# A change to a kernel

A Trainium2 kernel in raw Bass. Each change is traced through the code before it is run; then its result is given, and at the end why.

## The inputs

From the reference program:

~~~python
kernel_name = 'mk_decoder_preln_d1_seqx_r8_259a26'
~~~

The reference program's inputs, by name, type and shape:

~~~text
x: float32 [32, 64, 256]
ctx_2048: float32 [32, 64, 256]
L0_attn_Wq: float32 [256, 256]
L0_attn_Wk: float32 [256, 256]
L0_attn_Wv: float32 [256, 256]
L0_attn_Wo: float32 [256, 256]
L0_xattn_Wq: float32 [256, 256]
L0_xattn_bq: float32 [256]
L0_xattn_Wkv: float32 [256, 512]
L0_xattn_bkv: float32 [512]
L0_xattn_Wp: float32 [256, 256]
L0_xattn_bp: float32 [256]
L0_ffn_gate: float32 [8, 256]
L0_ffn_expert_bias: float32 [8]
L0_ffn_w1: float32 [8, 128, 256]
L0_ffn_w2: float32 [8, 256, 128]
L0_ffn_w3: float32 [8, 128, 256]
L0_ffn_shared_w1: float32 [128, 256]
L0_ffn_shared_w2: float32 [256, 128]
L0_ffn_shared_w3: float32 [128, 256]
~~~

## The kernel

This version passes the check below. Parts that the changes do not touch are left out, as marked.

~~~python
from contextlib import ExitStack
import numpy as np
import concourse.bass as bass
from concourse import mybir
F32 = mybir.dt.float32
BF16 = mybir.dt.bfloat16
F16 = mybir.dt.float16
U16 = mybir.dt.uint16
I32 = mybir.dt.int32
ALU = mybir.AluOpType
ACT = mybir.ActivationFunctionType
AX = mybir.AxisListType
P = 128
D = 256
C = D // P
# ... lines 16 to 18 left out
E = 8
EG = 4
F = 128
# ... lines 22 to 25 left out
HALF = NTOK // 2
RING = 4
# ... lines 28 to 34 stand in the diff
LN255 = float(np.log(255.0))
MAGIC = 1.5 * 2.0 ** 23
FLOOR = 1e-8
MARK = 3e38
UNIT = 2.0 ** -24
class Tile:
    def __init__(self, idx):
        self.idx, self.par = idx, idx % 2
# ... lines 43 to 46 left out
    def exists(self):
        return 0 <= self.idx < T
    def count(self, n, extra=0):
        return self.idx * n + extra
    def due(self, n, extra=0):
        return self.idx * n + extra if self.idx * n + extra > 0 else None
# ... lines 53 to 73 left out
def layer_kernel(nc, a):
    with ExitStack() as ctx:
        def sb(name, shape, dt=F32):
            return ctx.enter_context(nc.sbuf_tensor(name, shape, dt))
        def sem(name):
            return ctx.enter_context(nc.semaphore(name))
        ident = sb("ident", [P, P])
        ident_bf = sb("ident_bf", [P, P], BF16)
        ident_f16 = sb("ident_f16", [P, P], F16)
        rope_cos = sb("rope_cos", [P, HD])
# ... lines 84 to 90 stand in the diff
        b_xq = sb("b_xq", [1, D])
# ... lines 92 to 97 left out
        w_gate = sb("w_gate", [P, C, E])
        b_expert = sb("b_expert", [P, E])
        w_s1 = sb("w_s1", [P, C, F])
        w_s3 = sb("w_s3", [P, C, F])
# ... lines 102 to 128 left out
        x_in = sb("x_in", [P, 2, D])
        x_one = sb("x_one", [P, 2, D])
        x_two = sb("x_two", [P, D])
        x_out = sb("x_out", [P, D])
        stats = sb("stats", [P, 3, 6])
        mean_var = sb("mean_var", [P, 3, 2])
        var_eps = sb("var_eps", [P, 3])
        rstd = sb("rstd", [P, 3])
        shift = sb("shift", [P, 3])
        normed = sb("normed", [P, 3, D])
        normed_t = sb("normed_t", [P, 3, C, P])
# ... lines 140 to 156 left out
        sum_wide = sb("sum_wide", [P, D])
# ... lines 158 to 171 stand in the diff
        shared_h = sb("shared_h", [F, P])
        tanh = early[:, 0:2 * D].rearrange("p (e q) -> p e q", e=EG)
        expert_h = early[:, 2 * D:4 * D].bitcast(BF16).rearrange("p (e q) -> p e q", e=E)
# ... lines 175 to 178 left out
        def own_bank(t):
            return bank[5 if t.idx < 2 else 7]
# ... lines 181 to 186 left out
        ps_score = ctx.enter_context(nc.psum_tensor("ps_score", [P, 2, 2, KEYS], F32))
        ps_pv = ctx.enter_context(nc.psum_tensor("ps_pv", [P, 512], F32))
        bank = {n: ctx.enter_context(nc.psum_tensor(f"ps_{n}", [P, 512], F32)) for n in (5, 6, 7)}
# ... lines 190 to 196 left out
        w_loaded = sem("w_loaded")
# ... lines 198 to 227 left out
        ln_shifted = [sem(f"ln_shifted{i}") for i in range(3)]
        ln_scaled = [sem(f"ln_scaled{i}") for i in range(3)]
        ln_done = [sem(f"ln_done{i}") for i in range(3)]
        ln_turned = [sem(f"ln_turned{i}") for i in range(3)]
        ln_kept = [sem(f"ln_kept{i}") for i in range(3)]
        qkv_made = sem("qkv_made")
# ... lines 234 to 245 left out
        one_done = sem("one_done")
# ... lines 247 to 252 left out
        sum_spread = sem("sum_spread")
# ... lines 254 to 257 left out
        two_done = sem("two_done")
        gate_made = sem("gate_made")
# ... lines 260 to 269 stand in the diff
        hidden_tanhed = sem("hidden_tanhed")
# ... lines 271 to 274 left out
        settled = sem("settled")
        def over(ap, n):
            return ap.unsqueeze(2).to_broadcast([P, ap.shape[1], n])
        block = ctx.enter_context(nc.Block())
        @block.sync
        def _(sp):
            def load_x(t):
                if (due := (t + -1).due(1)) is not None:
                    sp.wait_ge(one_done, due)
                    sp.sem_inc(settled, 1)
                sp.dma_start(x_in[:, t.par, :], a["x"][bass.ds(t.idx, 1)].rearrange("o p d -> (o p) d")
                             ).then_inc(x_loaded[t.par], 16)
            load_x(Tile(0))
            for buf, name in ((ident, "ident"), (w_qkv, "w_qkv"), (rope_cos, "rope_cos"), (rope_sin, "rope_sin")):
                sp.dma_start(buf[:], a[name]).then_inc(qkv_loaded, 16)
            for buf, name in ((w_kv, "w_kv"), (b_k, "b_k"), (b_v, "b_v")):
                sp.dma_start(buf[:], a[name]).then_inc(kv_loaded, 16)
            for q in range(T // 4):
# ... lines 293 to 299 stand in the diff
            for n, name in enumerate(("w_1", "w_3", "w_2")):
                if n > 0:
                    sp.wait_ge(stage_cast, n)
                sp.dma_start(w_stage, a[name]).then_inc(stage_loaded, 16)
            def store(t):
                sp.wait_ge(out_done, t.count(1, 1))
                sp.sem_inc(settled, 1)
                sp.dma_start(a["out"][bass.ds(t.idx, 1)].rearrange("o p d -> (o p) d"), x_out[:]
                             ).then_inc(stored, 16)
            def turn(h, t):
                n = t.count(H, h)
                sp.wait_ge(prob_ready, n + 1)
                sp.sem_inc(settled, 1)
                if n == 0:
                    sp.wait_ge(v_turned, T // 4)
                    sp.sem_inc(settled, 1)
                if n == 2:
                    sp.wait_ge(stage_cast, 3)
                    sp.sem_inc(settled, 1)
                if (due := t.due(H, h - KEPT + 1)) is not None:
# ... lines 320 to 332 stand in the diff
            sp.wait_ge(stored, 16 * T)
        @block.gpsimd
        def _(pool):
# ... lines 336 to 338 left out
            pool.wait_ge(const_made, 2)
# ... lines 340 to 346 stand in the diff
                    ).then_inc(ln_scaled[kind], 1)
                pool.wait_ge(ln_scaled[kind], t.count(2, 1))
                pool.sem_inc(settled, 1)
                pool.tensor_tensor(rstd[:, kind:kind + 1], var_eps[:, kind:kind + 1], minus_half[:],
# ... lines 351 to 370 stand in the diff
                pool.tensor_tensor(hs[:], hs[:], over(hs_max[:], H), ALU.subtract).then_inc(hs_shift, 1)
            def norm_ho(t):
# ... lines 373 to 379 left out
                pool.tensor_tensor(ho_n[:], ho[:], over(hs_inv[:], HD), ALU.mult).then_inc(ho_done, 1)
            def spread_sums(t):
# ... lines 382 to 386 left out
                for c in range(C):
# ... lines 388 to 448 stand in the diff
                if (due := t.due(8)) is not None:
# ... lines 450 to 452 left out
                sn = rope_sin[:].rearrange("p (i j) -> p i j", j=2).unsqueeze(1).to_broadcast([P, 2 * H, HD // 2, 2])
                for j in range(2):
                    pool.tensor_tensor(out[:, :, :, j], sw[:, :, :, 1 - j], sn[:, :, :, j], ALU.mult
                        ).then_inc(rope_done, 1)
                pool.tensor_tensor(qk_rot[:], qk[:], rope_cos[:].unsqueeze(1).to_broadcast([P, 2 * H, HD]),
                                   ALU.mult).then_inc(rope_done, 1)
                pool.wait_ge(rope_done, t.count(4, 3))
                pool.sem_inc(settled, 1)
                pool.tensor_tensor(qk_rot[:], qk_rot[:], qk_sin[:], ALU.add).then_inc(rope_done, 1)
            def multiply(i, t, a_, b_):
# ... lines 463 to 465 left out
                pool.tensor_tensor(product[:, i % 2], a_, b_, ALU.mult).then_inc(multiplied, 1)
# ... lines 467 to 498 left out
            def body(t):
# ... lines 500 to 522 left out
                if a.exists():
# ... lines 524 to 528 left out
                    score_products(2, a)
# ... lines 530 to 548 stand in the diff
                    fold(G, a)
# ... lines 550 to 594 left out
        def _(act):
# ... lines 596 to 639 left out
            def ln_apply(kind, t):
                act.wait_ge(ln_shifted[kind], t.count(1, 1))
                if kind > 0:
                    act.wait_ge((one_done, two_done)[kind - 1], t.count(1, 1))
                if (due := t.due(1)) is not None:
                    act.wait_ge(ln_turned[kind], due)
                x = (x_in[:, t.par, :], x_one[:, t.par, :], x_two[:])[kind]
                act.activation(normed[:, kind, :], x, ACT.Identity, bias=shift[:, kind:kind + 1],
                               scale=rstd[:, kind:kind + 1]).then_inc(ln_done[kind], 1)
            def ln_keep(kind, t):
# ... lines 650 to 658 stand in the diff
                if i == 0:
                    if (due := t.due(4)) is not None:
                        act.wait_ge(rope_done, due)
                    act.copy(qk[:].rearrange("p h d -> p (h d)"), bank[6][:, :]).then_inc(qkv_kept, 1)
                else:
                    if (due := t.due(8)) is not None:
                        act.wait_ge(multiplied, due)
                    act.copy(v_tok[:].rearrange("p d h -> p h d"), heads(own_bank(t)[:, 0:D])).then_inc(qkv_kept, 1)
            def head_exp(t):
# ... lines 668 to 672 left out
                act.activation(hs_exp[:], hs[:], ACT.Exp, scale=HD ** -0.5).then_inc(hs_exped, 1)
# ... lines 674 to 715 left out
            def keep_xo(t):
# ... lines 717 to 719 left out
                act.copy(xo_raw[:].rearrange("p c q -> p (c q)"), ps_pv[:, 0:D]).then_inc(xo_kept, 1)
            def keep_one(t):
# ... lines 722 to 724 left out
                act.copy(x_one[:, t.par, :], one_bank(t)[:, 0:D]).then_inc(one_done, 1)
            def keep_two(t):
                act.wait_ge(ln_stat[2], t.count(2, 1))
                if (due := t.due(1)) is not None:
                    act.wait_ge(out_done, due)
# ... lines 730 to 736 stand in the diff
                act.wait_ge(shared_made, t.count(1, 1))
# ... lines 738 to 749 stand in the diff
                    act.wait_ge(hidden_chain, due)
                act.activation(tanh[:].rearrange("p e q -> p (e q)"), bank[(5, 7)[i]][:, :], ACT.Tanh, scale=0.5
                               ).then_inc(hidden_tanhed, 1)
            def body(t):
                a, n, m, o = t + 2, t + 1, t + -1, t + -2
# ... lines 755 to 762 stand in the diff
                        head_exp(n)
                    if h >= TURN and t.exists() and not by_dma(h - TURN):
# ... lines 765 to 776 stand in the diff
                        gate_tanhs(m)
                    if a.exists() and h == 6:
                        keep_qkv(1, a)
                    if a.exists() and h == 4 + behind:
# ... lines 781 to 783 left out
                    if n.exists() and h == 7 + late:
# ... lines 785 to 790 stand in the diff
                        shared_tanhs(m)
                    if t.exists():
# ... lines 793 to 805 stand in the diff
            act.wait_ge(kv_loaded, 16 * 3)
# ... lines 807 to 813 stand in the diff
                if u == 7:
                    keep_qkv(0, second)
                    keep_qkv(1, second)
# ... lines 817 to 824 stand in the diff
            keep_values(2)
# ... lines 826 to 828 left out
        def _(dve):
            def quantise_keys(u):
# ... lines 831 to 841 left out
                dve.tensor_tensor(kp, kp, over(k_inv[:], HD), ALU.mult).then_inc(k_chain, 1)
# ... lines 843 to 854 left out
            def low_part_of_keys(u):
# ... lines 856 to 858 left out
                dve.tensor_tensor(k_parts[:, r, :, :, 2, :].rearrange("p a h d -> p (a h) d"), kp,
                                  k_parts[:, r, :, :, 1, :].rearrange("p a h d -> p (a h) d"),
                                  ALU.subtract).then_inc(k_split, 1)
# ... lines 862 to 873 left out
            def value_maxima(c):
                dve.wait_ge(vt_kept, T // 4 * (c + 1))
# ... lines 876 to 882 stand in the diff
                dve.reciprocal(v_inv[:], v_scale[:]).then_inc(v_chain, 1)
                dve.wait_ge(v_chain, 4)
                for c in range(C):
                    dve.tensor_scalar(v_t[:, c, :], v_t[:, c, :], v_inv[:, c:c + 1], MAGIC, ALU.mult, ALU.add
                                      ).then_inc(v_chain, 1)
            def round_values():
                for c in range(C):
                    dve.wait_ge(v_chain, 5 + c)
                    dve.tensor_scalar(v_tq[:, c, :], v_t[:, c, :], MAGIC, None, ALU.subtract).then_inc(v_chain, 1)
# ... lines 892 to 980 left out
            def cross_sum(t):
# ... lines 982 to 984 left out
                dve.reciprocal(sum_inv[:], prob_sum[:, t.par, :]).then_inc(sum_inverted, 1)
            def cross_norm(t):
                dve.wait_ge(sum_turned, t.count(1, 1))
                dve.wait_ge(xo_kept, t.count(1, 1))
                if (due := t.due(1)) is not None:
# ... lines 990 to 1019 stand in the diff
                dve.wait_ge(chain, t.count(n, at + 1))
                dve.scalar_tensor_tensor(out=out, in0=th, scalar=0.5, in1=second, op0=ALU.mult, op1=ALU.mult
                                         ).then_inc(chain, 1)
            def shared_hidden(t):
# ... lines 1024 to 1026 left out
                silu_mul(t, shared_chain, 2, 0, shared_h[:], shared_tanh[:], bank[7][:, 0:P],
                         bank[7][:, P:2 * P])
            def expert_hidden(i, t):
                dve.wait_ge(hidden_tanhed, t.count(2, i + 1))
                dve.wait_ge(hidden_made, t.count(4, 2 * i + 2))
# ... lines 1032 to 1043 left out
            def loaded(t):
                dve.wait_ge(x_loaded[t.par], t.pairs(16, 16))
            def body(t):
                a, n, m, o = t + 2, t + 1, t + -1, t + -2
                late = 2 if t.starts() else 0
                behind = late // 2
                for h in range(H):
# ... lines 1051 to 1058 left out
                    if n.exists() and h == 13 + late:
                        largest_query(n)
# ... lines 1061 to 1067 stand in the diff
                    if n.exists() and not t.starts() and h == 6:
                        reduce_values(1, n)
# ... lines 1070 to 1092 left out
                    if a.exists() and h == 0:
                        loaded(a)
                        ln_gather(0, x_in[:, a.par, :], a)
                    if m.exists() and h == 11:
                        shared_hidden(m)
                    if n.exists() and h == 8 + late:
# ... lines 1099 to 1114 stand in the diff
            first, second = Tile(0), Tile(1)
            loaded(first)
            ln_gather(0, x_in[:, 0, :], first)
            ln_combine(0, first)
            dve.memset(routed_both[:].bitcast(F32), 0.0).then_inc(rows_set, 1)
# ... lines 1120 to 1153 left out
        def _(pe):
            def product_chunks(out, lhs, rhs, start=True, stop=True):
                for c in range(C):
                    mm = pe.matmul(out, lhs[c], rhs[c], start=start and c == 0, stop=stop and c == C - 1)
                return mm
            def turn_two(out, src):
                for c in range(C):
                    mm = pe.transpose(out[:, P * c:P * c + P], src[:, P * c:P * c + P], ident[:])
                return mm
            pe.wait_ge(qkv_loaded, 16 * 4)
            def key_product(u):
                if u - 2 > 0:
                    pe.wait_ge(k_split, u - 2)
                for i in range(2):
# ... lines 1168 to 1171 left out
                    mm = pe.matmul(o, ones_row[:], b_k[:], start=False, stop=True)
# ... lines 1173 to 1180 left out
            def turn_keys(t):
# ... lines 1182 to 1185 left out
                for j in range(H // 2):
                    mm = pe.transpose(ps_pv[:, :].bitcast(BF16)[:, P * j:P * j + P],
# ... lines 1188 to 1199 left out
            def turn_values(w):
# ... lines 1201 to 1204 left out
                for i in range(4):
                    for c in range(C):
                        t = 4 * w + i
                        mm = pe.transpose(out[:, D * i + P * c:D * i + P * c + P], v_tq[:, c, P * t:P * t + P],
# ... lines 1209 to 1218 left out
            def queries_or_keys(i, t):
                if (due := (t + -3).due(1)) is not None:
                    pe.wait_ge(out_done, due)
                if (due := t.due(2)) is not None:
                    pe.wait_ge(qkv_kept, due)
                pe.wait_ge(ln_kept[0], t.count(1, 1))
                mm = product_chunks(bank[6][:, D * i:D * i + D], [normed_t[:, 0, c, :] for c in range(C)],
                                    [w_qkv[:, c, D * i:D * i + D] for c in range(C)])
                if i == 1:
                    mm.then_inc(qkv_made, 1)
            def own_values(c, t):
                pe.wait_ge(ln_kept[0], t.count(1, 1))
                mm = pe.matmul(own_bank(t)[:, 0:D], normed_t[:, 0, c, :], w_qkv[:, c, 2 * D:3 * D], start=c == 0,
# ... lines 1232 to 1254 left out
            def q_turn(t):
                pe.wait_ge(q_chain, t.count(5, 5))
                for j in range(H // 2):
                    mm = pe.transpose(bank_bf[5][:, P * j:P * j + P],
# ... lines 1259 to 1267 left out
            def scores(h, i, t):
# ... lines 1269 to 1272 left out
                for b in range(2):
                    k0 = HALF * i + KEYS * b
                    mm = pe.matmul(ps_score[:, score_slot(n, i), b, :], queries[:, t.par, h // 2, h % 2, :],
                                   keys[:, h // 2, k0:k0 + KEYS], start=True, stop=True)
                mm.then_inc(score_made, 1)
            def turn(h, t):
# ... lines 1279 to 1282 left out
                for i in range(T):
                    mm = pe.transpose(out[:, P * i:P * i + P], prob[:, h % RING, P * i:P * i + P], ident_f16[:])
                mm.then_inc(turn_made, 1)
            def times_values(h, t):
# ... lines 1287 to 1297 left out
                for i in range(T):
                    for j in range(G):
                        mm = pe.matmul(out[j], beside_zeros(values, i, h + j), prob_t[:, t.count(H, h + j) % KEPT, i, :],
                                       start=(i == 0 and first), stop=(i == T - 1 and last))
                        if i == T - 1:
# ... lines 1303 to 1308 stand in the diff
            def xo_project(t):
# ... lines 1310 to 1314 left out
                pe.wait_ge(one_done, t.count(1, 1))
                out = bank[6][:, 0:D]
# ... lines 1317 to 1319 left out
            def gate_and_shared(i, t):
                xt = [normed_t[:, 2, c, :] for c in range(C)]
                if i == 0:
                    pe.wait_ge(ln_kept[2], t.count(1, 1))
                    product_chunks(bank[5][:, 0:E], xt, [w_gate[:, c, :] for c in range(C)]).then_inc(gate_made, 1)
                    if (t + 2).exists():
                        pe.wait_ge(one_done, (t + 2).count(1, 1))
# ... lines 1327 to 1347 stand in the diff
                    if (t + 2).exists():
                        pe.wait_ge(q_kept, (t + 2).count(2, 2))
                if i == 1 and j == 1:
                    pe.wait_ge(hidden_chain, t.count(4, 2))
                w = (w_1, w_3)[j]
                for e in range(EG):
                    mm = product_chunks(bank[b][:, P * e:P * e + P], [w[:, EG * i + e, c, :] for c in range(C)],
                                        [routed_t[:, EG * i + e, c, :] for c in range(C)])
                mm.then_inc(hidden_made, 1)
            def experts_out(t):
                pe.wait_ge(shared_chain, t.count(2, 2))
# ... lines 1359 to 1361 left out
                for e in range(E):
                    if e == EG:
                        pe.wait_ge(hidden_chain, t.count(4, 4))
                    mm = pe.matmul(out, expert_h[:, e, :], w_2[:, e, :], start=False, stop=(e == E - 1))
                mm.then_inc(moe_made, 1)
            def body(t):
                a, n, m, o = t + 2, t + 1, t + -1, t + -2
                late = 2 if t.starts() else 0
                behind = late // 2
                for h in range(H):
# ... lines 1372 to 1380 stand in the diff
                    if n.exists() and h == 12 + late:
                        ln_turn(1, n)
                    if m.exists() and h == 4:
# ... lines 1384 to 1390 stand in the diff
                    if n.exists() and h == 8 + late:
# ... lines 1392 to 1404 left out
                    if n.exists() and h == 13 + late:
                        q_turn(n)
                    if m.exists() and h == 10:
# ... lines 1408 to 1425 stand in the diff
                        times_values(0, t)
                    if n.exists() and h == 8 + late:
                        ho_project(n)
                    if h >= TURN and t.exists() and not by_dma(h - TURN):
                        turn(h - TURN, t)
                    if h < TURN and m.exists() and not by_dma(h - TURN):
# ... lines 1432 to 1439 stand in the diff
            ln_turn(0, first)
            queries_or_keys(0, first)
            queries_or_keys(1, first)
# ... lines 1443 to 1447 left out
            for u in range(T // 2 + 2):
# ... lines 1449 to 1455 stand in the diff
                    ln_turn(1, first)
# ... lines 1457 to 1460 left out
                if u == 6:
                    queries_or_keys(0, second)
                    queries_or_keys(1, second)
# ... lines 1464 to 1471 left out
def kernel(x, ctx_2048, L0_attn_Wq, L0_attn_Wk, L0_attn_Wv, L0_attn_Wo, L0_xattn_Wq, L0_xattn_bq,
# ... lines 1473 to 1488 left out
    arrays = {
# ... lines 1490 to 1500 left out
        "w_gate": chunked(np.asarray(L0_ffn_gate).T),
        "b_expert": np.broadcast_to(np.asarray(L0_ffn_expert_bias).reshape(1, E), (P, E)),
        "w_1": experts_in(L0_ffn_w1),
        "w_3": experts_in(L0_ffn_w3),
        "w_2": np.asarray(L0_ffn_w2).transpose(2, 0, 1),
        "w_s1": chunked(np.asarray(L0_ffn_shared_w1).T),
        "w_s3": chunked(np.asarray(L0_ffn_shared_w3).T),
        "w_s2": np.asarray(L0_ffn_shared_w2).T,
# ... lines 1509 to 1515 stand in the diff
    aps = {n: nc.dram_tensor(f"in_{n}", v.shape, F32, kind="ExternalInput").ap() for n, v in arrays.items()}
# ... lines 1517 to 1520 left out
~~~

## The check

Each version is built for the chip and then run in the instruction-level simulator with its race detector on. The run must end, and the outputs must be finite and agree with the reference within bounds. A version can fail by a data race, a semaphore race, a deadlock, NaN or inf, wrong values, a read of memory that it has not written, or a refusal by the build. The simulator fills memory that was never written with NaN and refuses most reads of bytes that still belong to an earlier tile.

## Change 1, to the kernel above

~~~diff
--- before.py
+++ after.py
@@ -28,7 +28,6 @@
 KEPT = 6
 LAG = 6
 TURN = 2
-POOL_NORMS = (0, 1, 2)
 BY_DMA = tuple(range(H))
 EPS = 1e-5
 FOLDED = (1, 2, 5, 6, 9, 10, 13, 14)
@@ -84,7 +83,6 @@
         rope_sin = sb("rope_sin", [P, HD])
         ones_row = sb("ones_row", [1, P])
         minus_half = sb("minus_half", [P, 1])
-        earlier = sb("earlier", [P, E, E])
         w_qkv = sb("w_qkv", [P, C, 3 * D])
         w_o = sb("w_o", [P, C, D])
         w_xq = sb("w_xq", [P, C, D])
@@ -158,14 +156,10 @@
         xo_raw = sb("xo_raw", [P, C, P])
         xo_t = sb("xo_t", [P, C, P])
         gate_tanh = sb("gate_tanh", [P, E])
-        gate = sb("gate", [P, 3, E])
-        ahead = sb("ahead", [P, E, E])
-        beats = sb("beats", [P, E, E])
-        ties = sb("ties", [P, E, E])
+        gate = sb("gate", [P, 4, E])
         routed_gate = sb("routed_gate", [P, E])
-        last_gate = sb("last_gate", [P, 4, E])
         routed_both = sb("routed_both", [P, 2, E * D], BF16)
-        gate_wide = routed_both[:, 0, :].bitcast(F32).rearrange("p (e q) -> p e q", e=E)
+        routed_tok = routed_both[:, 0, :].rearrange("p (e d) -> p e d", e=E)
         routed_t = routed_both[:, 1, :].rearrange("p (e c q) -> p e c q", e=E, c=C)
         k_parts = routed_both[:].rearrange("p r (a h b d) -> p r a h b d", a=2, h=H, b=4)
         shared_tanh = sb("shared_tanh", [F, P])
@@ -260,10 +254,8 @@
         shared_made = sem("shared_made")
         gate_tanhed = sem("gate_tanhed")
         gate_chain = sem("gate_chain")
-        last_chain = sem("last_chain")
-        gate_spread = sem("gate_spread")
-        gate_kept = sem("gate_kept")
-        routed_kept = sem("routed_kept")
+        routed_made = sem("routed_made")
+        routed_turned = sem("routed_turned")
         shared_tanhed = sem("shared_tanhed")
         shared_chain = sem("shared_chain")
         hidden_made = sem("hidden_made")
@@ -293,7 +285,7 @@
                 sp.dma_start(cond_t[:, :, KEYS * q:KEYS * q + KEYS], a["cond_t"][q]).then_inc(cond_loaded[q], 16)
             for buf, name in ((w_o, "w_o"), (w_xq, "w_xq"), (b_xq, "b_xq"), (w_p, "w_p"),
                               (b_p, "b_p"), (w_gate, "w_gate"), (b_expert, "b_expert"),
-                              (earlier, "earlier"), (w_s1, "w_s1"), (w_s3, "w_s3"),
+                              (w_s1, "w_s1"), (w_s3, "w_s3"),
                               (w_s2, "w_s2")):
                 sp.dma_start(buf[:], a[name]).then_inc(w_loaded, 16)
             load_x(Tile(1))
@@ -320,13 +312,23 @@
                     sp.wait_ge(pv_done, due)
                     sp.sem_inc(settled, 1)
                 sp.dma_start_transpose(prob_t[:, n % KEPT], prob[:, h % RING, :]).then_inc(prob_turned[n % KEPT], 16)
+            def turn_routed(t):
+                sp.wait_ge(routed_made, t.count(E, E))
+                sp.sem_inc(settled, 1)
+                if (due := t.due(4)) is not None:
+                    sp.wait_ge(hidden_made, due)
+                    sp.sem_inc(settled, 1)
+                sp.dma_start_transpose(routed_t.rearrange("p e c q -> p (e c) q"),
+                                       routed_tok.rearrange("p e d -> p (e d)")).then_inc(routed_turned, 16)
             def body(t):
                 for h in range(H):
+                    if (t + -1).exists() and h == 13:
+                        turn_routed(t + -1)
                     if t.exists() and by_dma(h):
                         turn(h, t)
                     if h == 9 and (t + 3).exists():
                         load_x(t + 3)
-                    if h == 4 and (t + -2).exists():
+                    if h == 5 and (t + -2).exists():
                         store(t + -2)
             load_x(Tile(2))
             over_tiles(body)
@@ -340,7 +342,7 @@
             def ln_scale(kind, t):
                 pool.wait_ge(ln_stat[kind], t.count(2, 2))
                 pool.sem_inc(settled, 1)
-                if kind not in POOL_NORMS and (due := t.due(1)) is not None:
+                if (due := t.due(1)) is not None:
                     pool.wait_ge(ln_done[kind], due)
                     pool.sem_inc(settled, 1)
                 pool.tensor_scalar(var_eps[:, kind:kind + 1], mean_var[:, kind, 1:2], EPS, None, ALU.add
@@ -351,20 +353,9 @@
                                    ALU.pow).then_inc(ln_scaled[kind], 1)
                 pool.wait_ge(ln_scaled[kind], t.count(2, 2))
                 pool.sem_inc(settled, 1)
-                if kind not in POOL_NORMS:
-                    pool.tensor_scalar(shift[:, kind:kind + 1], mean_var[:, kind, 0:1],
-                                       rstd[:, kind:kind + 1], -1.0, ALU.mult, ALU.mult
-                        ).then_inc(ln_shifted[kind], 1)
-                    return
-                if kind > 0:
-                    pool.wait_ge((one_done, two_done)[kind - 1], t.count(1, 1))
-                    pool.sem_inc(settled, 1)
-                if (due := t.due(1)) is not None:
-                    pool.wait_ge(ln_turned[kind], due)
-                    pool.sem_inc(settled, 1)
-                x = (x_in[:, t.par, :], x_one[:, t.par, :], x_two[:])[kind]
-                pool.tensor_scalar(normed[:, kind, :], x, mean_var[:, kind, 0:1], rstd[:, kind:kind + 1],
-                                   ALU.subtract, ALU.mult).then_inc(ln_done[kind], 1)
+                pool.tensor_scalar(shift[:, kind:kind + 1], mean_var[:, kind, 0:1],
+                                   rstd[:, kind:kind + 1], -1.0, ALU.mult, ALU.mult
+                    ).then_inc(ln_shifted[kind], 1)
             def shift_scores(t):
                 pool.wait_ge(hs_shift, t.count(2, 1))
                 pool.sem_inc(settled, 1)
@@ -388,61 +379,6 @@
                     of = sum_inv[:, 2 * G * c:2 * G * c + 2 * G].rearrange("p (j g) -> p g j", j=2)
                     pool.tensor_copy(sum_wide[:, P * c:P * c + P].rearrange("p (g j d) -> p g j d", g=G, j=2),
                                      of.unsqueeze(3).to_broadcast([P, G, 2, HD])).then_inc(sum_spread, 1)
-            def choose(t):
-                pool.wait_ge(gate_tanhed, t.count(1, 1))
-                pool.sem_inc(settled, 1)
-                if (due := t.due(2)) is not None:
-                    pool.wait_ge(gate_spread, due)
-                    pool.sem_inc(settled, 1)
-                sig, biased, rank = gate[:, 0, :], gate[:, 1, :], gate[:, 2, :]
-                mine = biased.unsqueeze(2).to_broadcast([P, E, E])
-                others = biased.unsqueeze(1).to_broadcast([P, E, E])
-                pool.tensor_scalar(sig, gate_tanh[:], 0.5, 0.5, ALU.mult, ALU.add).then_inc(gate_chain, 1)
-                pool.wait_ge(gate_chain, t.count(12, 1))
-                pool.sem_inc(settled, 1)
-                pool.tensor_tensor(biased, sig, b_expert[:], ALU.add).then_inc(gate_chain, 1)
-                pool.wait_ge(gate_chain, t.count(12, 2))
-                pool.sem_inc(settled, 1)
-                pool.tensor_tensor(ahead[:], others, mine, ALU.subtract).then_inc(gate_chain, 1)
-                pool.wait_ge(gate_chain, t.count(12, 3))
-                pool.sem_inc(settled, 1)
-                pool.tensor_scalar(ties[:], ahead[:], 0.0, None, ALU.is_equal).then_inc(gate_chain, 1)
-                pool.tensor_scalar(beats[:], ahead[:], 0.0, None, ALU.is_gt).then_inc(gate_chain, 1)
-                pool.wait_ge(gate_chain, t.count(12, 5))
-                pool.sem_inc(settled, 1)
-                pool.tensor_tensor(ties[:], ties[:], earlier[:], ALU.mult).then_inc(gate_chain, 1)
-                pool.wait_ge(gate_chain, t.count(12, 6))
-                pool.sem_inc(settled, 1)
-                pool.tensor_tensor(beats[:], beats[:], ties[:], ALU.add).then_inc(gate_chain, 1)
-                pool.wait_ge(gate_chain, t.count(12, 7))
-                pool.sem_inc(settled, 1)
-                pool.tensor_tensor(ties[:, :, 0:4], beats[:, :, 0:4], beats[:, :, 4:8], ALU.add
-                    ).then_inc(gate_chain, 1)
-                pool.wait_ge(gate_chain, t.count(12, 8))
-                pool.sem_inc(settled, 1)
-                pool.tensor_tensor(ties[:, :, 4:6], ties[:, :, 0:2], ties[:, :, 2:4], ALU.add
-                    ).then_inc(gate_chain, 1)
-                pool.wait_ge(gate_chain, t.count(12, 9))
-                pool.sem_inc(settled, 1)
-                pool.tensor_tensor(rank, ties[:, :, 4], ties[:, :, 5], ALU.add).then_inc(gate_chain, 1)
-                pool.wait_ge(gate_chain, t.count(12, 10))
-                pool.sem_inc(settled, 1)
-                pool.tensor_scalar(rank, rank, 2.0, None, ALU.is_lt).then_inc(gate_chain, 1)
-                pool.wait_ge(gate_chain, t.count(12, 11))
-                pool.sem_inc(settled, 1)
-                pool.tensor_tensor(routed_gate[:], rank, sig, ALU.mult).then_inc(gate_chain, 1)
-            def route(i, t):
-                pool.wait_ge(gate_kept, t.count(2, i + 1))
-                pool.sem_inc(settled, 1)
-                pool.wait_ge(ln_kept[2], t.count(1, 1))
-                pool.sem_inc(settled, 1)
-                if (due := t.due(4)) is not None:
-                    pool.wait_ge(hidden_made, due)
-                    pool.sem_inc(settled, 1)
-                pool.tensor_tensor(routed_t[:, EG * i:EG * i + EG],
-                                   normed_t[:, 2].unsqueeze(1).to_broadcast([P, EG, C, P]),
-                                   gate_wide[:, EG * i:EG * i + EG, :].unsqueeze(2).to_broadcast([P, EG, C, P]),
-                                   ALU.mult).then_inc(routed_kept, 1)
             def rope(t):
                 pool.wait_ge(qkv_kept, t.count(2, 1))
                 pool.sem_inc(settled, 1)
@@ -530,19 +466,13 @@
                     score_products(3, a)
                 if n.exists():
                     ln_scale(1, n)
-                if m.exists() and t.exists():
-                    choose(m)
                 if a.exists():
                     fold(2, a)
                     fold(3, a)
                     fold_more(2, a)
                     fold_more(3, a)
-                if m.exists() and t.exists():
-                    route(0, m)
                 if a.exists():
                     shift_scores(a)
-                if m.exists() and t.exists():
-                    route(1, m)
                 if a.exists():
                     value_products(0, a)
                     value_products(1, a)
@@ -650,9 +580,6 @@
                 act.wait_ge(ln_turned[kind], t.count(1, 1))
                 if (due := t.due((2, 1, 1)[kind])) is not None:
                     act.wait_ge((qkv_made, xq_made, shared_made)[kind], due)
-                if kind == 2:
-                    if (due := t.due(2)) is not None:
-                        act.wait_ge(routed_kept, due)
                 act.copy(normed_t[:, kind].rearrange("p c q -> p (c q)"), bank[5][:, 0:D]).then_inc(ln_kept[kind], 1)
             def keep_qkv(i, t):
                 act.wait_ge(qkv_made, t.count(2, i + 1))
@@ -730,7 +657,7 @@
                 act.copy(x_two[:], bank[6][:, 0:D]).then_inc(two_done, 1)
             def gate_tanhs(t):
                 act.wait_ge(gate_made, t.count(1, 1))
-                if (due := t.due(12, -11)) is not None:
+                if (due := t.due(6, -5)) is not None:
                     act.wait_ge(gate_chain, due)
                 act.activation(gate_tanh[:], bank[5][:, 0:E], ACT.Tanh, scale=0.5).then_inc(gate_tanhed, 1)
             def shared_tanhs(t):
@@ -738,12 +665,13 @@
                 if (due := t.due(2)) is not None:
                     act.wait_ge(shared_chain, due)
                 act.activation(shared_tanh[:], bank[7][:, 0:P], ACT.Tanh, scale=0.5).then_inc(shared_tanhed, 1)
-            def keep_gates(i, t):
-                act.wait_ge(gate_spread, t.count(2, i + 1))
-                if (due := t.due(2)) is not None:
-                    act.wait_ge(routed_kept, due)
-                act.copy(gate_wide[:, EG * i:EG * i + EG, :].rearrange("p e q -> p (e q)"), bank[6 + i][:, :]
-                         ).then_inc(gate_kept, 1)
+            def route(e, t):
+                if e == 0:
+                    act.wait_ge(gate_chain, t.count(6, 6))
+                    if (due := t.due(16)) is not None:
+                        act.wait_ge(routed_turned, due)
+                act.activation(routed_tok[:, e, :], normed[:, 2, :], ACT.Copy, scale=routed_gate[:, e:e + 1]
+                               ).then_inc(routed_made, 1)
             def hidden_tanh(i, t):
                 act.wait_ge(hidden_made, t.count(4, 2 * i + 1))
                 if (due := t.due(4, 2 * i)) is not None:
@@ -755,8 +683,8 @@
                 late = 2 if t.starts() else 0
                 behind = late // 2
                 for h in range(H):
-                    if o.exists() and h == 0:
-                        hidden_tanh(1, o)
+                    if o.exists() and h in (1, 2):
+                        hidden_tanh(h - 1, o)
                     if n.exists() and h == 13 + late:
                         keep_queries(n)
                     if t.starts() and h == 2:
@@ -765,12 +693,15 @@
                         keep_turned(h - TURN, t)
                     if h < TURN and m.exists() and not by_dma(h - TURN):
                         keep_turned(H + h - TURN, m)
-                    if m.exists() and t.exists() and h == 13:
-                        keep_gates(1, m)
-                    if m.exists() and h == 14:
-                        hidden_tanh(0, m)
+                    if m.exists() and h in (12, 13):
+                        for e in range(EG * (h - 12), EG * (h - 12) + EG):
+                            route(e, m)
                     if m.exists() and h == 6:
                         keep_two(m)
+                    if m.exists() and h == 8:
+                        ln_apply(2, m)
+                    if n.exists() and h == 10 + late:
+                        ln_apply(1, n)
                     if m.exists() and h == 9:
                         ln_keep(2, m)
                     if m.exists() and h == 10:
@@ -785,6 +716,8 @@
                         keep_ho(n)
                     if n.exists() and h == 11 + late:
                         ln_keep(1, n)
+                    if a.exists() and h == 1 + behind:
+                        ln_apply(0, a)
                     if a.exists() and h == 2 + behind:
                         ln_keep(0, a)
                     if m.exists() and h == 10:
@@ -793,13 +726,10 @@
                         exp_head(h, t)
                     if m.exists() and h == 1:
                         keep_xo(m)
-                    if m.exists() and t.exists() and h == 12:
-                        keep_gates(0, m)
                     if n.exists() and h == 7 + late:
                         keep_one(n)
             first, second = Tile(0), Tile(1)
-            if 0 not in POOL_NORMS:
-                ln_apply(0, first)
+            ln_apply(0, first)
             ln_keep(0, first)
             keep_qkv(0, first)
             keep_qkv(1, first)
@@ -807,7 +737,7 @@
             for u in range(T // 2 + 2):
                 if u == 5:
                     head_exp(first)
-                if u == 5 and 0 not in POOL_NORMS:
+                if u == 5:
                     ln_apply(0, second)
                 if u == 6:
                     ln_keep(0, second)
@@ -817,8 +747,7 @@
                 if u == 8:
                     keep_ho(first)
                 if u == 9:
-                    if 1 not in POOL_NORMS:
-                        ln_apply(1, first)
+                    ln_apply(1, first)
                     ln_keep(1, first)
                 keys_and_values(u)
             keep_queries(first)
@@ -876,7 +805,7 @@
                 dve.tensor_reduce(v_max[:, c:c + 1], v_t[:, c, :], AX.X, ALU.max, apply_absolute_value=True
                                   ).then_inc(v_chain, 1)
             def scale_values():
-                dve.wait_ge(w_loaded, 16 * 11)
+                dve.wait_ge(w_loaded, 16 * 10)
                 dve.wait_ge(v_chain, 2)
                 dve.tensor_scalar(v_scale[:], v_max[:], 1.0 / 127.0, FLOOR, ALU.mult, ALU.max).then_inc(v_chain, 1)
                 dve.wait_ge(v_chain, 3)
@@ -990,30 +919,24 @@
                     dve.wait_ge(xo_projected, due)
                 dve.tensor_tensor(xo_t[:].rearrange("p c q -> p (c q)"), bank[5][:, 0:D],
                                   xo_raw[:].rearrange("p c q -> p (c q)"), ALU.mult).then_inc(xo_done, 1)
-            def choose_last(t):
-                sig, biased, marked, best = (last_gate[:, i, :] for i in range(4))
+            def choose(t):
+                sig, biased, marked, best = (gate[:, i, :] for i in range(4))
                 dve.wait_ge(gate_tanhed, t.count(1, 1))
-                dve.tensor_scalar(sig, gate_tanh[:], 0.5, 0.5, ALU.mult, ALU.add).then_inc(last_chain, 1)
-                dve.wait_ge(last_chain, 1)
+                dve.tensor_scalar(sig, gate_tanh[:], 0.5, 0.5, ALU.mult, ALU.add).then_inc(gate_chain, 1)
+                dve.wait_ge(gate_chain, t.count(6, 1))
                 dve.scalar_tensor_tensor(out=biased, in0=sig, scalar=1.0, in1=b_expert[:], op0=ALU.mult, op1=ALU.add
-                                         ).then_inc(last_chain, 1)
-                dve.wait_ge(last_chain, 2)
-                dve.max(best, biased).then_inc(last_chain, 1)
-                dve.wait_ge(last_chain, 3)
-                dve.memset(best[:, 2:8], -MARK).then_inc(last_chain, 1)
-                dve.wait_ge(last_chain, 4)
-                dve.match_replace(marked, best, biased, MARK).then_inc(last_chain, 1)
-                dve.wait_ge(last_chain, 5)
-                dve.wait_ge(gate_spread, t.count(2))
+                                         ).then_inc(gate_chain, 1)
+                dve.wait_ge(gate_chain, t.count(6, 2))
+                dve.max(best, biased).then_inc(gate_chain, 1)
+                dve.wait_ge(gate_chain, t.count(6, 3))
+                dve.memset(best[:, 2:8], -MARK).then_inc(gate_chain, 1)
+                dve.wait_ge(gate_chain, t.count(6, 4))
+                dve.match_replace(marked, best, biased, MARK).then_inc(gate_chain, 1)
+                dve.wait_ge(gate_chain, t.count(6, 5))
+                if (due := t.due(E)) is not None:
+                    dve.wait_ge(routed_made, due)
                 dve.scalar_tensor_tensor(out=routed_gate[:], in0=marked, scalar=MARK, in1=sig, op0=ALU.is_equal,
-                                         op1=ALU.mult).then_inc(last_chain, 1)
-            def route_last(i, t):
-                dve.wait_ge(gate_spread, t.count(2, i + 1))
-                dve.wait_ge(ln_kept[2], t.count(1, 1))
-                dve.wait_ge(hidden_made, t.count(4))
-                dve.tensor_tensor(routed_t[:, EG * i:EG * i + EG], normed_t[:, 2].unsqueeze(1).to_broadcast([P, EG, C, P]),
-                                  bank[6 + i][:, :].rearrange("p (e q) -> p e q", e=EG).unsqueeze(2).to_broadcast([P, EG, C, P]),
-                                  ALU.mult).then_inc(routed_kept, 1)
+                                         op1=ALU.mult).then_inc(gate_chain, 1)
             def silu_mul(t, chain, n, at, out, th, first_, second):
                 dve.scalar_tensor_tensor(out=th, in0=th, scalar=1.0, in1=first_, op0=ALU.add, op1=ALU.mult
                                          ).then_inc(chain, 1)
@@ -1061,7 +984,7 @@
                         quantise_queries(n)
                     if n.exists() and not t.starts() and h == 6:
                         sum_scores(n)
-                    if o.exists() and h == 0:
+                    if o.exists() and h == 1:
                         expert_hidden(0, o)
                     if n.exists() and not t.starts() and h == 6:
                         invert_sums(n)
@@ -1099,16 +1022,11 @@
                         dve.wait_ge(ho_projected, n.count(1, 1))
                         ln_gather(1, one_bank(n)[:, 0:D], n)
                         ln_combine(1, n)
-                    if o.exists() and h == 1:
+                    if o.exists() and h == 2:
                         expert_hidden(1, o)
-                    if m.exists() and not t.exists() and h == 14:
-                        route_last(1, m)
-                    if m.exists() and not t.exists():
-                        if h == 10:
-                            choose_last(m)
-                        if h == 13:
-                            route_last(0, m)
-                    if o.exists() and h == 2:
+                    if m.exists() and h == 10:
+                        choose(m)
+                    if o.exists() and h == 3:
                         add_out(o)
                     if t.exists():
                         bias(h, t)
@@ -1303,6 +1221,8 @@
                             mm.then_inc(pv_done, 1)
             def sum_turn(t):
                 pe.wait_ge(sum_spread, t.count(2, 2))
+                if (t + 3).exists():
+                    pe.wait_ge(ln_kept[0], (t + 3).count(1, 1))
                 for c in range(C):
                     mm = pe.transpose(bank[5][:, P * c:P * c + P], sum_wide[:, P * c:P * c + P], ident[:])
                 mm.then_inc(sum_turned, 1)
@@ -1327,21 +1247,13 @@
                     product_chunks(bank[7][:, 0:P], [w_s1[:, c, :] for c in range(C)], xt)
                 else:
                     product_chunks(bank[7][:, P:2 * P], [w_s3[:, c, :] for c in range(C)], xt).then_inc(shared_made, 1)
-            def spread_gates(i, t):
-                if (t + 1).exists():
-                    pe.wait_ge(gate_chain, t.count(12, 12))
-                else:
-                    pe.wait_ge(last_chain, 6)
-                pe.wait_ge(two_done, t.count(1, 1))
-                if i == 1:
-                    pe.wait_ge(shared_chain, t.count(2, 2))
-                for e in range(EG):
-                    mm = pe.matmul(bank[6 + i][:, P * e:P * e + P], routed_gate[:, EG * i + e:EG * i + e + 1]
-                                   .to_broadcast([P, P]), ident[:], start=True, stop=True)
-                mm.then_inc(gate_spread, 1)
             def experts(i, j, t):
                 b = ((5, 6), (7, 5))[i][j]
-                pe.wait_ge(routed_kept, t.count(2, i + 1))
+                pe.wait_ge(routed_turned, t.count(16, 16))
+                if i == 1 and j == 0:
+                    pe.wait_ge(shared_chain, t.count(2, 2))
+                if i == 0 and j == 1:
+                    pe.wait_ge(two_done, t.count(1, 1))
                 if i == 0 and j == 0:
                     if t.starts():
                         pe.wait_ge(stage_cast, 3)
@@ -1372,9 +1284,8 @@
                     if t.starts() and h == 0:
                         pe.wait_ge(keys_ready, T)
                         pe.wait_ge(values_half, 2)
-                    if m.exists() and h == 14:
-                        spread_gates(1, m)
                     if o.exists() and h == 0:
+                        experts(0, 0, o)
                         experts(0, 1, o)
                     if t.exists():
                         scores(h, 0, t)
@@ -1384,7 +1295,7 @@
                         sum_turn(m)
                     if a.exists() and h == 5:
                         own_values(0, a)
-                    if o.exists() and h == 2:
+                    if o.exists() and h == 3:
                         experts_out(o)
                     if t.exists() and h == 11:
                         times_values(G, t)
@@ -1408,18 +1319,15 @@
                         gate_and_shared(0, m)
                     if o.exists() and h == 0:
                         experts(1, 0, o)
-                    if o.exists() and h == 1:
+                    if o.exists() and h == 2:
                         experts(1, 1, o)
                     if n.exists() and h == 12 + late:
                         xq(n)
                     if m.exists() and h == 2:
                         times_values(3 * G, m)
-                    if m.exists() and h == 13:
-                        spread_gates(0, m)
                     if a.exists() and h == 4 + behind:
+                        queries_or_keys(0, a)
                         queries_or_keys(1, a)
-                    if a.exists() and h == 3 + behind:
-                        queries_or_keys(0, a)
                     if t.exists() and h == 7:
                         if t.starts():
                             pe.wait_ge(zeros_set, 1)
@@ -1432,8 +1340,6 @@
                         turn(H + h - TURN, m)
                     if m.exists() and h == 10:
                         gate_and_shared(1, m)
-                    if m.exists() and h == 14:
-                        experts(0, 0, m)
                     if a.exists() and h == 6:
                         own_values(1, a)
             first, second = Tile(0), Tile(1)
@@ -1449,7 +1355,7 @@
                 if u < T // 4:
                     pe.wait_ge(cond_loaded[u], 16)
                 if u == 8:
-                    pe.wait_ge(w_loaded, 16 * 11)
+                    pe.wait_ge(w_loaded, 16 * 10)
                     ho_turn(first)
                     ho_project(first)
                 if u == 9:
@@ -1509,7 +1415,6 @@
         "rope_cos": cos,
         "rope_sin": sin,
         "ident": np.eye(P, dtype=np.float32),
-        "earlier": np.broadcast_to(np.tril(np.ones((E, E), np.float32), -1), (P, E, E)),
     }
     arrays = {n: np.ascontiguousarray(v) for n, v in arrays.items()}
     nc = bacc.Bacc("TRN2", target_bir_lowering=False, num_devices=1, dynamic_dma_scratch_size=8192)
~~~

### Trace

1. The diff, hunk by hunk.
 - Constants and buffers: `POOL_NORMS`, `earlier`, `ahead`, `beats`, `ties`, `last_gate` and `gate_wide` go. `gate` becomes [P,4,E]. `routed_tok` is bf16 over `routed_both[:, 0]`; `routed_t` stays on half 1.
 - Semaphores: `routed_made` and `routed_turned` replace `last_chain`, `gate_spread`, `gate_kept`, `routed_kept`.
 - SP: one load fewer; new `turn_routed(t-1)` at h 13; `store` at h 5.
 - Pool: norms end at `shift`; `choose` and `route` go.
 - Act: `ln_apply` at h 1+behind, 8, 10+late and in the start; `route(e, m)` at h 12 and 13; `hidden_tanh` at h 1, 2; `gate_tanhs` waits `due(6, -5)`.
 - DVE: `choose(m)` at h 10 with six `gate_chain` counts; `expert_hidden` at 1, 2; `add_out` at 3; `w_loaded` at 160.
 - PE: `spread_gates` goes; `experts` (0,0), (0,1), (1,0) at h 0 and (1,1) at h 2; `experts_out` at 3; both `queries_or_keys` at 4+behind; `sum_turn` gains a wait on `ln_kept[0]`.
 - Host: `earlier` goes.

2. Does 16*10 match the loads? `w_o, w_xq, b_xq, w_p, b_p, w_gate, b_expert, w_s1, w_s3, w_s2` is ten, so 160. DVE's read of `b_expert` in `choose` follows its own `wait_ge(w_loaded, 16 * 10)` in `scale_values`.

3. Pool norm to Act. Pool writes `rstd` and `shift`, and the last raises `ln_shifted[kind]`. Act waits `ln_shifted` at idx+1, then for kinds 1 and 2 `one_done` / `two_done`, and `ln_turned` at idx before overwriting `normed`. The next tile's `ln_scale` waits `ln_done[kind]` at idx before overwriting `rstd`. Tile 0 has no due; tile 1 waits 1. These edges close.

4. Does `ln_apply(1, first)` at u == 9 hang, since no `keep_one(first)` is printed in the loop? The old Pool waited `one_done` at 1 before raising `ln_done[1]`, which had to precede Act's `ln_keep(1, first)` at the same u. The increment therefore comes without anything Act issues from that point on, and `ln_apply` sits directly before `ln_keep`.

5. Act's other new stalls. At h 8 `ln_apply(2, m)` follows `keep_two(m)` at h 6. At h 10 `ln_apply(1, n)` precedes `gate_tanhs(m)`, and DVE `choose(m)` at h 10 waits on the latter. Pool's `ln_scale(1, n)` needs DVE statistics of h 8, before `choose`. Pool formerly ran `choose` after `ln_scale(1, n)`, so nothing ahead of it needed `gate_tanhs`. With `late` 2 (t = 0) `ln_apply(1, n)` is at 12 and `keep_one(n)` at 9. No cycle.

6. The gate chain. Six increments per tile: for tile 1 the waits are 7, 8, 9, 10, 11, and Act waits `count(6, 6)` = 12. `gate_tanhs` of tile 1 waits 6-5 = 1, which is tile 0's read of `gate_tanh`. `routed_gate` is overwritten only after `routed_made` at 8*idx, so Act's eight scale reads are over. `sig` of the next tile is written after DVE's `expert_hidden` of the earlier one, whose chain runs through that tile's `routed_made` and `gate_chain`, because `hidden_chain` follows `hidden_made`, which follows `routed_turned`. The max, -MARK fill and `match_replace` sequence is the arithmetic of `choose_last`.

7. `route` and the DMA. `routed_tok[:, e, :]` is [128, 256] bf16, the input `normed[:, 2, :]` is tokens by D, and the scale is [P,1] per token. The ScalarE page of the Trainium skill allows a [128,1] scale. Source column e*256 + c*128 + p lands at partition p, block e*2+c, which is `routed_t[p, e, c, q]`: the layout PE reads. The 2048 two-byte columns have the extent of `prob[:, h % RING, :]`. Tile 1's first `route` waits `routed_turned` at 16; SP waits `routed_made` at 16 and `hidden_made` at 4; PE waits `routed_turned` at 32. One transfer is outstanding on this semaphore, so no mixed count.

8. Two transpose streams in flight corrupt each other, as the Trainium skill's DMA page states; these transposes are all issued from SP, with `BY_DMA` covering every head, so there is one stream.

9. The bytes of `routed_both` also hold `k_parts`. PE's key turns come before `gate_made` of tile 0 in PE order, and the DMA and `route` both sit behind `gate_made` through Act and DVE. Ordered. `normed[:, 2]` is rewritten at the next h 8 after Act's `hidden_tanh` waited on `hidden_made`, which lies beyond `routed_made`; the new reads are covered.

10. SP progress. At h 13 SP waits Act's h 13 routes before `turn(13)`. Act reaches them after `exp_head(12)`, which needs ring slot 12 % 4 = 0 freed by `turn(8)`, already issued. `hidden_made` for tile m needs 4*m, the experts of o, at PE h 0 and 2 of this tile. `turn(14)` needs heads up to 8 multiplied, and PE does that before the next tile's h 0 experts. No cycle. At t = T, `turn_routed(T-1)` still runs, as it depends on t-1 alone.

11. Experts in tile t. PE h 0 issues (0,0) bank 5, (0,1) bank 6, (1,0) bank 7; `hidden_made` reaches 4o+3. Act h 1 `hidden_tanh(0)` needs 4o+1; DVE h 1 needs 4o+2. PE h 2 (1,1) bank 5 waits `hidden_chain` 4o+2. Act h 2 needs 4o+3 and chain 4o+2, DVE h 2 needs 4o+4, PE h 3 `experts_out` needs chain 4o+4, and DVE `add_out` h 3 follows. Each step leans on an earlier one. `keep_xo(m)` at Act h 1 needs PE h 2, whose expert wait needs only the earlier Act `hidden_tanh(0)`.

12. Banks. Bank 5 at h 0: `q_kept` at (o+2), or in the tail `routed_turned`, which implies `gate_tanhs` has read. Bank 6: `wait_ge(two_done, ...)`, now on (0,1). Bank 7: `shared_chain` on (1,0). Bank 6 again at h 4: `queries_or_keys` waits `out_done` for o. Own values in bank 7 at h 5 follow `experts_out`'s wait on chain 4o+4.

13. `sum_turn(m)` at h 4 writes bank 5, and `queries_or_keys(0, a)` with its `ln_kept[0]` wait has moved behind it. The new `ln_kept[0]` wait for m+3 = a restores that edge; Act's copy is at h 2, ahead of it.

14. Is `ln_turn(0, a)`, also bank 5, safe against (1,1) at h 2 and `experts_out` moved to h 3? Its call is among left-out lines after `experts_out` in the body. For kind 1, PE is one head ahead of Act (`ln_turn(1)` at 12, `ln_keep(1)` at 11), which would fit h 3 for `ln_keep(0)` at 2. At h 3 the chain wait of `experts_out` stands before it. At h 2 it would race, but no printed line shows that.

15. Weighing. No fault follows from the printed lines. The riskiest new access is bank 5's reuse around heads 2 to 4, closed by `pe.wait_ge(hidden_chain, t.count(4, 4))` and the new `ln_kept[0]` wait; the hidden place of `ln_turn(0, a)` leaves a residual bank race. The version is expected to pass.

Verdict before the run: it passes the check (chance of passing: 77 in 100).

### Result

The version passed the check. It also gave the right result on a Trainium2 chip.

## Why change 1 passed

A near version failed with a data race:

~~~text
PsumBankConflict: PSUM bank conflict (core 0): PE WRITE(ps_5) and the earlier Activation READ(ps_5) both use PSUM bank 5, partitions 0-31, and nothing orders them: the earlier instruction is Activation instruction #92 and engine PE is only synchronized with Activation instructions through #89.
Prior Instruction I-4182 : ACT TensorCopy wait:S[qkv_made]>=6 out=[dt.float32@normed_t_set:[[768, 128], [1, 256]]] in=[dt.float32@ps_5_set:[[512, 128], [1, 256]]]  update:S[ln_kept0]++1
[cut]
~~~

From that version to this one:

~~~diff
--- before.py
+++ after.py
@@ -1222,4 +1222,6 @@
             def sum_turn(t):
                 pe.wait_ge(sum_spread, t.count(2, 2))
+                if (t + 3).exists():
+                    pe.wait_ge(ln_kept[0], (t + 3).count(1, 1))
                 for c in range(C):
                     mm = pe.transpose(bank[5][:, P * c:P * c + P], sum_wide[:, P * c:P * c + P], ident[:])
~~~

The change moves `queries_or_keys(0, a)` on PE from `h == 3 + behind` to `h == 4 + behind`, at a place behind `sum_turn(m)`. That call holds `pe.wait_ge(ln_kept[0], t.count(1, 1))`. At head 3 it had, as a side effect, kept `sum_turn(m)` at head 4 from overwriting bank 5 while Act's `ln_keep(0, a)` was still copying `bank[5][:, 0:D]` into `normed_t`. After the move, the other waits printed ahead of `sum_turn` do not cover that copy.

The near version shows the loss. Its Act copy waits `qkv_made>=6`, which is `t.due(2)` for tile 3, and raises `ln_kept0`. PE writes `ps_5` while synchronized with Act only through #89, and the copy is #92. The message does not name the PE instruction. It is likely `sum_turn` of tile 0 in `body` of tile 1, since the only difference is in that function. The added `pe.wait_ge(ln_kept[0], (t + 3).count(1, 1))` waits for 4 there: with t = m, t + 3 is a.

The rule is in the message and in the Trainium skill's PSUM page: two engines on one bank and quadrant must be ordered. In the last tiles `(t + 3).exists()` is false, and there is no copy for such a tile to protect.

The trace in hindsight. Step 13 decided it: it saw `queries_or_keys(0, a)` move behind `sum_turn(m)` and closed the gap with the new `ln_kept[0]` wait, the very line the near version lacks. Step 14 guessed the head of `ln_turn(0, a)`, whose call is in left-out lines; the pass leaves no bank 5 race there in the simulator. Step 4, on `keep_one(first)`, and step 10, on PE multiplying head 8 before the next tile's experts, also rested on calls not printed. The finished run settles both against a deadlock.

To carry over. When a call on PE is moved past another, list the waits inside it and check whether a call it now follows relied on them for a PSUM bank; here the wait guarding `normed_t` had also guarded bank 5.
